# Combine phase: token layer norm moved to hardware batch statistics on the vector engine and a scale-and-shift on the scalar engine

A Trainium2 kernel in raw Bass, reviewed for correctness before it was run.

## The reference

~~~python
import numpy as np
import jax
import jax.numpy as jnp
def _softmax(x, axis=-1):
    return jax.nn.softmax(x, axis=axis)
def _gelu(x):
    return jax.nn.gelu(x, approximate=True)
def _silu(x):
    return jax.nn.silu(x)
def _sigmoid(x):
    return jax.nn.sigmoid(x)
def _layernorm(x, axis=-1, eps=1e-5):
    m = jnp.mean(x, axis=axis, keepdims=True)
    v = jnp.var(x, axis=axis, keepdims=True)
    return (x - m) / jnp.sqrt(v + eps)
def _scatter_add(tgt, idx, src, axis=0):
    return tgt.at[idx].add(src)
def _segment_sum(src, seg, n):
    return jax.ops.segment_sum(src, seg, n)
kernel_name = 'mk_metaformer_d1_conv_nhwc128_9d13c5'
def setup_inputs(seed: int = 0):
    np.random.seed(seed)
    _w = jnp.asarray
    def _rec_inputs():
        import jax
        import jax.numpy as jnp
        _gk = jax.random.key(seed)
        x = -0.0003929 + 0.9999 * jax.random.normal(jax.random.fold_in(_gk, 1), (4, 256, 128, 128), jnp.float32)
        return x
    x = _rec_inputs()
    def _L0_conv_setup():
        import jax, jax.numpy as jnp
        import numpy as np
        C = 256
        NH = 16
        HD = C // NH
        H = 128
        W = 128
        N = 4
        D = float(np.sqrt(C))
        def _conv1x1(w, x):
            return jnp.einsum('oc,nchw->nohw', w, x)
        key = jax.random.key(seed)
        ks = jax.random.split(key, 12)
        u = lambda k, s: jax.random.uniform(k, s, jnp.float32, 0.1, 0.9)
        nrm = lambda k, s: jax.random.normal(k, s, jnp.float32) * 0.02
        return {'x': jax.random.normal(ks[0], (N, C, H, W), jnp.float32), 'wq': nrm(ks[1], (C, C)), 'wk': nrm(ks[2], (C, C)), 'wv': nrm(ks[3], (C, C)), 'wo': nrm(ks[4], (C, C)), 'rq': u(ks[5], (NH, HD, W, W)), 'rk': u(ks[6], (NH, HD, W, W)), 'rv': u(ks[7], (NH, HD, W, W)), 'Gq': u(ks[8], (NH, 1, 1, 1)), 'Gk': u(ks[9], (NH, 1, 1, 1)), 'Gv1': u(ks[10], (NH, 1, 1, 1)), 'Gv2': u(ks[11], (NH, 1, 1, 1))}
    _L0_conv_all = _L0_conv_setup()
    _L0_conv_in = {k: v for k, v in _L0_conv_all.items() if k in ('wq', 'wk', 'wv', 'wo', 'rq', 'rk', 'rv', 'Gq', 'Gk', 'Gv1', 'Gv2', )}
    del _L0_conv_all
    def _L0_ffn_setup():
        import jax, jax.numpy as jnp
        import numpy as np
        B, S, D, E, H, O, K = (512, 2048, 128, 64, 512, 128, 8)
        key = jax.random.key(seed)
        k0, k1, k2, k3 = jax.random.split(key, 4)
        x = jax.random.normal(k0, (B, S, D), dtype=jnp.float32)
        gate_w = jax.random.normal(k1, (E, D), dtype=jnp.float32) * (1.0 / np.sqrt(D))
        gate_b = jnp.zeros((E,), dtype=jnp.float32)
        weight1 = jax.random.uniform(k2, (E, D + 1, H), dtype=jnp.float32, minval=-1.0, maxval=1.0) * (1.0 / np.sqrt(D + 1))
        weight2 = jax.random.uniform(k3, (E, H + 1, O), dtype=jnp.float32, minval=-1.0, maxval=1.0) * (1.0 / np.sqrt(H + 1))
        return {'x': x, 'gate_w': gate_w, 'gate_b': gate_b, 'weight1': weight1, 'weight2': weight2}
    _L0_ffn_all = _L0_ffn_setup()
    _L0_ffn_in = {k: v for k, v in _L0_ffn_all.items() if k in ('gate_w', 'gate_b', 'weight1', 'weight2', )}
    del _L0_ffn_all
    return {
        "x": x,
        "L0_conv_wq": _L0_conv_in["wq"],
        "L0_conv_wk": _L0_conv_in["wk"],
        "L0_conv_wv": _L0_conv_in["wv"],
        "L0_conv_wo": _L0_conv_in["wo"],
        "L0_conv_rq": _L0_conv_in["rq"],
        "L0_conv_rk": _L0_conv_in["rk"],
        "L0_conv_rv": _L0_conv_in["rv"],
        "L0_conv_Gq": _L0_conv_in["Gq"],
        "L0_conv_Gk": _L0_conv_in["Gk"],
        "L0_conv_Gv1": _L0_conv_in["Gv1"],
        "L0_conv_Gv2": _L0_conv_in["Gv2"],
        "L0_ffn_gate_w": _L0_ffn_in["gate_w"],
        "L0_ffn_gate_b": _L0_ffn_in["gate_b"],
        "L0_ffn_weight1": _L0_ffn_in["weight1"],
        "L0_ffn_weight2": _L0_ffn_in["weight2"],
    }
def reference(x, L0_conv_wq, L0_conv_wk, L0_conv_wv, L0_conv_wo, L0_conv_rq, L0_conv_rk, L0_conv_rv, L0_conv_Gq, L0_conv_Gk, L0_conv_Gv1, L0_conv_Gv2, L0_ffn_gate_w, L0_ffn_gate_b, L0_ffn_weight1, L0_ffn_weight2):
    import jax
    import jax.numpy as jnp
    def _L0_conv_ref(x, wq, wk, wv, wo, rq, rk, rv, Gq, Gk, Gv1, Gv2):
        import jax, jax.numpy as jnp
        import numpy as np
        C = 256
        NH = 16
        HD = C // NH
        H = 128
        W = 128
        N = 4
        D = float(np.sqrt(C))
        def _conv1x1(w, x):
            return jnp.einsum('oc,nchw->nohw', w, x)
        n = x.shape[0]
        q = _conv1x1(wq, x).reshape(n, NH, HD, H, W)
        k = _conv1x1(wk, x).reshape(n, NH, HD, H, W)
        v = _conv1x1(wv, x).reshape(n, NH, HD, H, W)
        qk = jnp.einsum('nhcij,nhciw->nhijw', q, k) / D
        qrq = jnp.einsum('nhcij,chjw->nhijw', q, rq) / D
        krk = jnp.einsum('nhcij,chjw->nhijw', k, rk) / D
        weight = jax.nn.softmax(qk + Gq * qrq + Gk * krk, axis=3)
        out = jnp.einsum('nhijw,nhciw->nhcij', weight, Gv1 * v) + jnp.einsum('nhijw,chjw->nhcij', weight, Gv2 * rv)
        out = out.reshape(n, C, H, W)
        return _conv1x1(wo, out)
    def _L0_ffn_ref(x, gate_w, gate_b, weight1, weight2):
        import jax, jax.numpy as jnp
        import numpy as np
        B, S, D, E, H, O, K = (512, 2048, 128, 64, 512, 128, 8)
        Bn, Sn, Dn = x.shape
        logits = jnp.einsum('bsd,ed->bse', x, gate_w) + gate_b
        probs = jax.nn.softmax(logits, axis=1)
        vals, idx = jax.lax.top_k(probs.transpose(0, 2, 1), K)
        topv = vals.transpose(0, 2, 1)
        topi = idx.transpose(0, 2, 1)
        flat_idx = topi.reshape(Bn, K * E)
        gathered = jnp.take_along_axis(x, flat_idx[:, :, None], axis=1)
        gathered = gathered.reshape(Bn, K, E, Dn)
        pooled = jnp.einsum('bked,bke->bed', gathered, topv)
        ones = jnp.ones((E, Bn, 1), dtype=x.dtype)
        h = jnp.concatenate([pooled.transpose(1, 0, 2), ones], axis=-1)
        h = jax.nn.gelu(jnp.einsum('ebd,edh->ebh', h, weight1), approximate=False)
        h = jnp.concatenate([h, ones], axis=-1)
        out = jnp.einsum('ebh,eho->ebo', h, weight2)
        out = out.transpose(1, 0, 2)
        weighted = jnp.einsum('beo,bke->bkeo', out, topv).reshape(Bn, K * E, O)
        outputs = jnp.zeros((Bn, Sn, O), dtype=x.dtype)
        outputs = outputs.at[jnp.arange(Bn)[:, None], flat_idx].add(weighted)
        return outputs
    def _gn(v, G=32, eps=1e-5):
        B_, H_, W_, C_ = v.shape
        g = v.reshape(B_, H_, W_, G, C_ // G)
        m = jnp.mean(g, axis=(1, 2, 4), keepdims=True)
        s = jnp.var(g, axis=(1, 2, 4), keepdims=True)
        return ((g - m) / jnp.sqrt(s + eps)).reshape(v.shape)
    def _ln_c(v, eps=1e-6):
        m = jnp.mean(v, axis=-1, keepdims=True)
        s = jnp.var(v, axis=-1, keepdims=True)
        return (v - m) / jnp.sqrt(s + eps)
    def _ln_t(v, eps=1e-5):
        m = jnp.mean(v, axis=-1, keepdims=True)
        s = jnp.var(v, axis=-1, keepdims=True)
        return (v - m) / jnp.sqrt(s + eps)
    def _to_tokens(v):
        B_, H_, W_, C_ = v.shape
        return v.reshape(B_, H_ * W_, C_)
    def _from_tokens(t, like):
        return t.reshape(like.shape)
    x = x + _L0_conv_ref(_ln_c(x), L0_conv_wq, L0_conv_wk, L0_conv_wv, L0_conv_wo, L0_conv_rq, L0_conv_rk, L0_conv_rv, L0_conv_Gq, L0_conv_Gk, L0_conv_Gv1, L0_conv_Gv2)
    t = _to_tokens(x)
    t = t + _L0_ffn_ref(_ln_t(t), L0_ffn_gate_w, L0_ffn_gate_b, L0_ffn_weight1, L0_ffn_weight2)
    x = _from_tokens(t, x)
    return x
_drawn_inputs = setup_inputs
def setup_inputs(seed=0):
    import zlib
    import numpy as np
    out = dict(_drawn_inputs(seed))
    spreads = {'L0_ffn_gate_b': (0.0, 0.1)}
    factors = {'L0_conv_wq': 8.0,
     'L0_conv_wk': 8.0,
     'L0_conv_wv': 8.0,
     'L0_conv_rq': 8.0,
     'L0_conv_rk': 8.0,
     'L0_conv_rv': 8.0,
     'L0_conv_Gq': 8.0,
     'L0_conv_Gk': 8.0,
     'L0_conv_Gv1': 8.0,
     'L0_ffn_gate_w': 8.0,
     'L0_ffn_weight1': 8.0,
     'L0_ffn_weight2': 8.0}
    for name, (base, spread) in spreads.items():
        noise = np.random.default_rng([zlib.crc32(name.encode()), seed]).standard_normal(out[name].shape)
        drawn = base * np.exp(spread * noise) if base else spread * noise
        out[name] = jnp.asarray(drawn.astype(out[name].dtype))
    for name, factor in factors.items():
        out[name] = (out[name] * factor).astype(out[name].dtype)
    return out
~~~

## The kernel before

This version passed the check below.

Parts that the change does not touch are left out, as marked.

~~~python
from contextlib import ExitStack
import concourse.bass as bass
from concourse import mybir
P = 128
ALU = mybir.AluOpType
ACT = mybir.ActivationFunctionType
BF16 = mybir.dt.bfloat16
F32 = mybir.dt.float32
U32 = mybir.dt.uint32
AX_X = mybir.AxisListType.X
N, C, H, W = 4, 256, 128, 128
NH = 16
HD = C // NH
PIX = H * W
CHALF = C // P
EXPERTS, TOPK, HID = 64, 8, 512
CONV_EPS, TOKEN_EPS = 1e-6, 1e-5
ROOT = float(C) ** -0.25
BANK = 512
LARGEST = 3.4e38
class Scope:
    def __init__(self, nc, ctx, phase):
        self.nc, self.ctx, self.phase = nc, ctx, phase
    def sb(self, name, shape, dt=F32):
        return self.ctx.enter_context(self.nc.sbuf_tensor(f"{self.phase}_{name}", shape, dt))
    def ps(self, name, shape, dt=F32):
        return self.ctx.enter_context(self.nc.psum_tensor(f"{self.phase}_{name}", shape, dt))
    def sem(self, name):
        return self.ctx.enter_context(self.nc.semaphore(f"{self.phase}_{name}"))
# ... lines 30 to 34 left out
def prepare(nc, d):
    with ExitStack() as ctx:
# ... lines 37 to 87 left out
        def _(dve):
# ... lines 89 to 93 left out
            for a in range(CHALF):
                dve.tensor_scalar(w_in[:, 2, a], w_in[:, 2, a], gain_v[:, a:a + 1], None, ALU.mult).then_inc(w_scaled, 1)
            for m in range(2):
                dve.tensor_scalar(w_in[:, m], w_in[:, m], ROOT, None, ALU.mult).then_inc(w_scaled, 1)
            dve.tensor_scalar(gain_r[:, :], gain_r[:, :], ROOT, None, ALU.mult).then_inc(w_scaled, 1)
            for b in range(8):
                m, a = b // 2, b % 2
# ... lines 101 to 135 left out
ROWS = 8
CHUNK = ROWS * W
NCHUNK = N * PIX // CHUNK
GROUPS = CHALF * ROWS
G = 4
PAIR = 2
class LayerNorm:
    TICKS = 8
    def __init__(self, s, eps):
# ... lines 145 to 148 left out
        self.tick, self.squared, self.rooted = s.sem("ln_tick"), s.sem("ln_squared"), s.sem("ln_rooted")
    def mean_of(self, dve, x, k):
        tick, base = self.tick, self.TICKS * k
        dve.tensor_reduce(self.t[:, :], x, AX_X, ALU.add).then_inc(tick, 1)
        dve.wait_ge(tick, base + 1)
        dve.tensor_scalar(self.mean[:, :], self.t[:, :], -1.0 / W, None, ALU.mult).then_inc(tick, 1)
    def centre(self, dve, x, k):
        tick, base = self.tick, self.TICKS * k
        dve.wait_ge(tick, base + 2)
        return dve.tensor_tensor(self.xc[:, :, :], x, self.mean[:, :].unsqueeze(2).broadcast_to([P, GROUPS, W]), ALU.add)
    def square(self, act, centred, count):
        act.wait_ge(centred, count)
        act.activation(self.sq[:, :, :], self.xc[:, :, :], ACT.Square).then_inc(self.squared, 1)
    def variance(self, dve, k):
        tick, base = self.tick, self.TICKS * k
        dve.wait_ge(self.squared, k + 1)
        dve.tensor_reduce(self.t[:, :], self.sq[:, :, :], AX_X, ALU.add).then_inc(tick, 1)
        dve.wait_ge(tick, base + 3)
        dve.tensor_scalar(self.var[:, :], self.t[:, :], 1.0 / W, self.eps, ALU.mult, ALU.add).then_inc(tick, 1)
    def root(self, act, k):
        act.wait_ge(self.tick, self.TICKS * k + 4)
        act.activation(self.std[:, :], self.var[:, :], ACT.Sqrt).then_inc(self.rooted, 1)
    def scale(self, dve, out, k):
        tick, base = self.tick, self.TICKS * k
        dve.wait_ge(self.rooted, k + 1)
        dve.reciprocal(self.inv[:, :], self.std[:, :]).then_inc(tick, 1)
        dve.wait_ge(tick, base + 5)
        dve.tensor_tensor(self.t[:, :], self.inv[:, :], self.inv[:, :], ALU.mult).then_inc(tick, 1)
        dve.wait_ge(tick, base + 6)
        dve.scalar_tensor_tensor(out=self.t[:, :], in0=self.t[:, :], scalar=-0.5, in1=self.var[:, :], op0=ALU.mult, op1=ALU.mult).then_inc(tick, 1)
        dve.wait_ge(tick, base + 7)
        dve.scalar_tensor_tensor(out=self.inv[:, :], in0=self.t[:, :], scalar=1.5, in1=self.inv[:, :], op0=ALU.add, op1=ALU.mult).then_inc(tick, 1)
        dve.wait_ge(tick, base + 8)
        return dve.tensor_tensor(out, self.xc[:, :, :], self.inv[:, :].unsqueeze(2).broadcast_to([P, GROUPS, W]), ALU.mult)
# ... lines 183 to 190 left out
def project(nc, d):
    with ExitStack() as ctx:
        s = Scope(nc, ctx, "proj")
        TILES = 8
# ... lines 195 to 213 left out
        def _(sp):
# ... lines 215 to 219 left out
            with sp.Fori(0, N) as n:
                with sp.Fori(0, H // ROWS // 2) as i:
                    for u in range(2):
                        k = n * (H // ROWS) + i * 2 + u
                        sp.wait_ge(centred, k + 1)
                        for a in range(CHALF):
                            sp.dma_start(x[u][:, a * ROWS:(a + 1) * ROWS, :].rearrange("c i w -> c (i w)"),
                                         x_in[bass.ds(n, 1), :, a, bass.ds((i * 2 + u) * CHUNK, CHUNK)].rearrange("n c x -> (n c) x")).then_inc(x_loaded[u], 16)
        @block.vector
        def _(dve):
            dve.sem_inc(v_done, 8)
            def body(k, u, first, last):
                def normalise(m, v):
                    dve.wait_ge(x_loaded[v], 16 * m + 32 - 16 * v)
                    ln.mean_of(dve, x[v][:, :, :], m)
                    ln.centre(dve, x[v][:, :, :], m).then_inc(centred, 1)
                    ln.variance(dve, m)
                    dve.wait_ge(v_done, 4 * m + 4)
                    ln.scale(dve, xn[v][:, :, :].rearrange("c a (i w) -> c (a i) w", w=W), m).then_inc(xn_ready, 1)
                if first:
                    normalise(0, 0)
# ... lines 241 to 244 left out
        def _(act):
# ... lines 246 to 250 left out
            def body(k, u, first, last):
# ... lines 252 to 257 left out
                def store(m, v):
                    act.wait_ge(qk_read, TILES * m + TILES + 4)
                    act.dma_start(d["qk"][:, bass.ds(m * CHUNK, CHUNK)].rearrange("(t o) x -> o t x", t=4), qk_out[v][:, :, :]).then_inc(stored[v], 16)
                    act.wait_ge(v_read, 4 * m + 8)
                    act.dma_start(d["v_t"][:, :, bass.ds(m * ROWS, ROWS), :].rearrange("h w i c -> w h (i c)"),
                                  v_out[v][:, :, :, :].rearrange("w h i c -> w h (i c)")).then_inc(v_stored[v], 16)
                if first:
                    ln.square(act, centred, 3)
                    ln.root(act, 0)
                act.wait_ge(stored[u], 8 * k - 8 * u + 16)
                for j in range(TILES):
# ... lines 269 to 274 left out
                    if j == 2 and not last:
                        ln.square(act, centred, k + 4)
                    if j == 4:
                        value(0)
                        value(1)
                    if j == 5 and not last:
                        ln.root(act, k + 1)
                value(2)
                value(3)
# ... lines 284 to 311 left out
IU = 64
HU = H // IU
UPH = N * HU
UNITS = NH * UPH
BUFS = 4
JG = W // G
JB = BANK // IU
ROUNDS = 2 * JG // JB
PR = 8
PIECES = IU // PR
HR = PR // 2
HALVES = IU // HR
FILLS = IU // 16
HROWS = IU // 2
JT = JG // 2
STORES_G = JG // JT
STORES_R = W // JT
QUARTERS = JG // JB
TURN = 6 * BUFS
def attend(nc, d):
    with ExitStack() as ctx:
# ... lines 333 to 335 left out
        qk = [s.sb(f"qk{b}", [P, IU // PAIR, JG, PAIR]) for b in range(2)]
        own = [s.sb(f"own{b}", [P, 2, ROWS // PAIR, W, PAIR]) for b in range(2)]
        rv = s.sb("rv", [P, W, HD])
        vt = [s.sb(f"vt{a}", [P, HROWS, HD]) for a in range(2)]
# ... lines 340 to 351 left out
        rel_done, own_done, rel_read, begun, added = (s.sem(n) for n in ("rel_done", "own_done", "rel_read", "begun", "added"))
        exped, summed, inverted, normed = (s.sem(n) for n in ("exped", "summed", "inverted", "normed"))
        v_done, r_done, v_read, r_read = (s.sem(n) for n in ("v_done", "r_done", "v_read", "r_read"))
        cleared = s.sem("cleared")
# ... lines 356 to 358 left out
        def row_of(p, r):
            return HROWS * (p // (PIECES // 2)) + ROWS * (2 * (p % 2) + r // HR) + HR * (p % (PIECES // 2) // 2) + r % HR
        def piece(tile, p):
            first = row_of(p, 0) - row_of(p, 0) % (2 * ROWS)
            at = HR * (p % (PIECES // 2) // 2)
            if len(tile.shape) == 2:
                return tile[:, first:first + 2 * ROWS].rearrange("w (x r) -> w x r", x=2)[:, :, at:at + HR]
            return tile[:, first:first + 2 * ROWS, :].rearrange("w (x r) j -> w x r j", x=2)[:, :, at:at + HR, :]
        def later(eng, semaphore, value):
            if not (isinstance(value, int) and value <= 0):
# ... lines 369 to 578 left out
        def _(act):
# ... lines 580 to 587 left out
            def exp_half(u, v, p):
                act.wait_ge(added, HALVES * u + p + 1)
                for r in range(HR):
                    i = row_of(p // 2, p % 2 * HR + r)
                    last = act.activation(scores[v % BUFS][:, i, :], scores[v % BUFS][:, i, :], ACT.Exp, bias=negmax[v % BUFS][:, i:i + 1], scale=-1.0)
                last.then_inc(exped, 1)
            def read_r(u, b):
# ... lines 595 to 620 left out
        def _(dve):
            def sums_of(u, v, k):
                dve.wait_ge(exped, HALVES * u + 2 * k + 2)
                dve.tensor_reduce(piece(total[v], k), piece(scores[v], k), AX_X, ALU.add).then_inc(summed, 1)
                dve.wait_ge(summed, PIECES * u + k + 1)
                dve.reciprocal(piece(inverse[v], k), piece(total[v], k)).then_inc(inverted, 1)
            def read_v(u, b):
                dve.wait_ge(v_done, FILLS * u + b + 1)
# ... lines 629 to 631 left out
            def add_and_largest(u, v, p):
                dve.wait_ge(own_done, PIECES * u + p + 1)
                if p == 0:
                    dve.wait_ge(rel_read, ROUNDS * u + ROUNDS)
                dve.sem_inc(begun, 1)
                for r in range(PR):
                    i = row_of(p, r)
                    last = dve.tensor_tensor_reduce(out=scores[v][:, i, :], in0=ps[:, 2 * (p % 2) + r // HR, (r % HR) * W:(r % HR + 1) * W], in1=scores[v][:, i, :],
                                                    scale=-1.0, scalar=LARGEST, op0=ALU.add, op1=ALU.min, accum_out=negmax[v][:, i:i + 1])
                    if r % HR == HR - 1:
                        last.then_inc(added, 1)
            BEHIND = 2
# ... lines 644 to 662 left out
        def _(pool):
            def scale_relative(h, a):
                part = slice(a * JB, (a + 1) * JB)
                pool.wait_ge(rs_loaded[a], 128 * h + 128)
                pool.wait_ge(gain_loaded, 128 * h + 128)
                pool.tensor_tensor(rs[:, part, :], rs[:, part, :], gain[:, :].unsqueeze(2).broadcast_to([P, JB, W]), ALU.mult).then_inc(rs_ready[a], 1)
            def normalise(u, v, p):
                pool.wait_ge(inverted, PIECES * u + p + 1)
                pool.tensor_tensor(piece(scores[v], p), piece(scores[v], p), piece(inverse[v], p).unsqueeze(3).broadcast_to([P, 2, HR, W]),
                                   ALU.mult).then_inc(normed, 1)
            def head(h, last):
                for k in range(UPH):
                    for p in range(PIECES):
                        if k == UPH - 2 and not last and p % 2 == 1:
                            scale_relative(h + 1, p // 2)
                        normalise(UPH * h + k, k % BUFS, p)
            for a in range(QUARTERS):
                scale_relative(0, a)
            with pool.Fori(0, NH - 1) as h:
                head(h, False)
            head(NH - 1, True)
def combine(nc, d):
    with ExitStack() as ctx:
        s = Scope(nc, ctx, "comb")
        PER = H // ROWS
        sum_v = [s.sb(f"sum_v{u}", [P, CHALF, CHUNK]) for u in range(2)]
        sum_r = [s.sb(f"sum_r{u}", [P, CHALF, STORES_R, ROWS, JT]) for u in range(2)]
        x = [s.sb(f"x{u}", [P, CHALF, CHUNK]) for u in range(2)]
        att = [s.sb(f"att{u}", [P, CHALF, CHUNK]) for u in range(2)]
        x1 = [s.sb(f"x1{u}", [P, CHALF, CHUNK]) for u in range(2)]
        tn = [s.sb(f"tn{u}", [P, GROUPS, W]) for u in range(2)]
        tnt = s.sb("tnt", [P, 4, BANK])
        logits = s.sb("logits", [P, P, H])
        wo = s.sb("wo", [P, CHALF, C])
        gate = s.sb("gate", [EXPERTS, W])
        gate_t = s.sb("gate_t", [P, EXPERTS])
        gate_b = s.sb("gate_b", [P, 1])
        ident = s.sb("ident", [P, P])
        top = s.sb("top", [P, TOPK])
        top_at = s.sb("top_at", [P, TOPK], U32)
        neg = s.sb("neg", [P, 1])
        expsum = s.sb("expsum", [P, 1])
        y_ps = s.ps("y_ps", [P, 4, BANK])
        t_ps = s.ps("t_ps", [P, 2, BANK])
        l_ps = s.ps("l_ps", [P, 2, BANK])
        ln = LayerNorm(s, TOKEN_EPS)
        consts_loaded, ident_zero, ident_ready, gate_turned, gate_ready = (s.sem(n) for n in ("consts_loaded", "ident_zero", "ident_ready", "gate_turned", "gate_ready"))
        loaded = [s.sem(f"loaded{u}") for u in range(2)]
        att_ready, y_done, x1_ready, centred, tn_ready = (s.sem(n) for n in ("att_ready", "y_done", "x1_ready", "centred", "tn_ready"))
        turned, tnt_ready, l_done, l_ready = (s.sem(n) for n in ("turned", "tnt_ready", "l_done", "l_ready"))
        x1_stored = [s.sem(f"x1_stored{u}") for u in range(2)]
        cleared, topped, found, negated, summed, cand_stored = (s.sem(n) for n in ("cleared", "topped", "found", "negated", "summed", "cand_stored"))
        block = ctx.enter_context(nc.Block())
        x_in, x1_out = (d[n].rearrange("n (a c) i w -> n c a (i w)", a=CHALF) for n in ("x", "out"))
        DMAS = 2 + 2 + 2
        def images(eng, body, after=None):
            with eng.Fori(0, N) as n:
                body(n * PER, 0, 0)
                body(n * PER + 1, 1, 1)
                with eng.Fori(1, PER // 2 - 1) as i:
                    for u in range(2):
                        body(n * PER + 2 * i + u, u, 2)
                body(n * PER + PER - 2, 0, PER - 2)
                body(n * PER + PER - 1, 1, PER - 1)
                if after:
                    after(n)
        @block.sync
        def _(sp):
            sp.dma_start(wo[:, :, :], d["w_t"][3].rearrange("(a c) o -> c a o", a=CHALF)).then_inc(consts_loaded, 16)
            sp.dma_start(gate[:, :], d["gate_w"]).then_inc(consts_loaded, 16)
            for a in range(CHALF):
                sp.dma_start(gate_b[a * EXPERTS:(a + 1) * EXPERTS, :], d["gate_b"].rearrange("(e z) -> e z", z=1)).then_inc(consts_loaded, 16)
            with sp.Fori(0, N) as n:
                with sp.Fori(0, PER // 2) as i:
                    for u in range(2):
                        at = 2 * i + u
                        k = n * PER + at
                        sp.wait_ge(att_ready, 2 * k + 2)
                        for a in range(CHALF):
                            sp.dma_start(sum_v[u][:, a, :], d["att_v"].rearrange("n (a c) x -> n a c x", a=CHALF)[bass.ds(n, 1), a, :, bass.ds(at * CHUNK, CHUNK)]
                                         .rearrange("n c x -> (n c) x")).then_inc(loaded[u], 16)
                            sp.dma_start(sum_r[u][:, a].rearrange("c g i j -> c g (i j)"),
                                         d["att_r"].rearrange("n (a c) g i j -> n a c g (i j)", a=CHALF)[bass.ds(n, 1), a, :, :, bass.ds(at * ROWS * JT, ROWS * JT)]
                                         .rearrange("n c g x -> (n c) g x")).then_inc(loaded[u], 16)
                        sp.wait_ge(x1_ready, 4 * k + 4)
                        for a in range(CHALF):
                            sp.dma_start(x[u][:, a, :], x_in[bass.ds(n, 1), :, a, bass.ds(at * CHUNK, CHUNK)]
                                         .rearrange("n c x -> (n c) x")).then_inc(loaded[u], 16)
        @block.gpsimd
        def _(pool):
            make_identity(pool, ident, ident_zero, ident_ready)
            pool.sem_inc(att_ready, 4)
            with pool.Fori(0, N * PER // 2) as i:
                for u in range(2):
                    k = 2 * i + u
                    pool.wait_ge(loaded[u], i * 16 * DMAS + 16 * DMAS)
                    pool.wait_ge(y_done, 4 * k + 4)
                    for a in range(CHALF):
                        pool.tensor_tensor(att[u][:, a, :].rearrange("c (i g j) -> c i g j", i=ROWS, g=STORES_R),
                                           sum_v[u][:, a, :].rearrange("c (i g j) -> c i g j", i=ROWS, g=STORES_R),
                                           sum_r[u][:, a].rearrange("c g i j -> c i g j"), ALU.add).then_inc(att_ready, 1)
        @block.tensor
        def _(pe):
            pe.sem_inc(y_done, 8)
            pe.wait_ge(ident_ready, 1)
            pe.wait_ge(consts_loaded, 64)
            pe.transpose(t_ps[:, 0, 0:EXPERTS], gate[:, :], ident[0:EXPERTS, 0:EXPERTS]).then_inc(gate_turned, 1)
            pe.wait_ge(gate_ready, 1)
            def project_out(k, u):
                pe.wait_ge(att_ready, 2 * k + 6)
                for b in range(4):
                    sub, o = b // 2, b % 2
                    pe.wait_ge(x1_ready, 4 * k + b + 5)
                    for a in range(CHALF):
                        last = pe.matmul(y_ps[:, b], wo[:, a, o * P:(o + 1) * P], att[u][:, a, sub * BANK:(sub + 1) * BANK],
                                         start=a == 0, stop=a == CHALF - 1)
                    last.then_inc(y_done, 1)
            def body(k, u, place):
                if place == 0:
                    project_out(k, 0)
                    project_out(k + 1, 1)
                if place < PER - 2:
                    project_out(k + 2, u)
                pe.wait_ge(tn_ready, k + 1)
                for q in range(4):
                    pe.wait_ge(tnt_ready, 4 * k + q + 1)
                    a, rows = q // 2, range(4 * (q % 2), 4 * (q % 2) + 4)
                    for r, i in enumerate(rows):
                        last = pe.transpose(t_ps[:, q % 2, r * P:(r + 1) * P], tn[u][:, a * ROWS + i, :], ident[:, :])
                    last.then_inc(turned, 1)
                pe.wait_ge(tnt_ready, 4 * k + 6)
                for sub in range(2):
                    pe.wait_ge(l_ready, 2 * k + sub + 1)
                    for a in range(CHALF):
                        last = pe.matmul(l_ps[a * EXPERTS:(a + 1) * EXPERTS, sub], gate_t[:, :], tnt[:, 2 * a + sub, :], start=True, stop=True,
                                         tile_position=(0, a * EXPERTS))
                    last.then_inc(l_done, 1)
            images(pe, body)
        @block.vector
        def _(dve):
            dve.sem_inc(x1_ready, 8)
            dve.wait_ge(gate_turned, 1)
            dve.tensor_copy(gate_t[:, :], t_ps[:, 0, 0:EXPERTS]).then_inc(gate_ready, 1)
            def residual(k, u, half_k):
                for b in range(4):
                    sub, o = b // 2, b % 2
                    dve.wait_ge(y_done, 4 * k + b + 9)
                    if b == 0:
                        dve.wait_ge(loaded[u], 8 * DMAS * k - 8 * DMAS * u + 16 * DMAS)
                        dve.wait_ge(x1_stored[u], 16 * k - 16 * u + 32)
                    at = slice(sub * BANK, (sub + 1) * BANK)
                    dve.tensor_tensor(x1[u][:, o, at], y_ps[:, b], x[u][:, o, at], ALU.add).then_inc(x1_ready, 1)
            def body(k, u, place):
                if place == 0:
                    residual(k, 0, 0)
                dve.wait_ge(x1_ready, 4 * k + 12)
                rows = x1[u][:, :, :].rearrange("c a (i w) -> c (a i) w", w=W)
                ln.mean_of(dve, rows, k)
                ln.centre(dve, rows, k).then_inc(centred, 1)
                if place < PER - 1:
                    residual(k + 1, 1 - u, 0)
                ln.variance(dve, k)
                dve.wait_ge(turned, 4 * k + 4)
                ln.scale(dve, tn[u][:, :, :], k).then_inc(tn_ready, 1)
            def best(n):
                dve.wait_ge(l_ready, 2 * PER * n + 2 * PER + 2)
                dve.wait_ge(cand_stored, 48 * n + 48)
                dve.memset(neg[:, :], 0.0).then_inc(cleared, 1)
                every = logits[:, :, :].rearrange("p c i -> p (c i)")
                dve.max(top[:, :], every).then_inc(topped, 1)
                dve.wait_ge(cleared, n + 1)
                dve.wait_ge(topped, n + 1)
                dve.tensor_scalar(neg[:, :], top[:, 0:1], -1.0, None, ALU.mult).then_inc(negated, 1)
                dve.max_index(top_at[:, :], top[:, :], every).then_inc(found, 1)
            images(dve, body, best)
        @block.scalar
        def _(act):
            act.sem_inc(turned, 8)
            act.sem_inc(tnt_ready, 2)
            act.sem_inc(l_ready, 2)
            act.sem_inc(cand_stored, 48)
            for u in range(2):
                act.sem_inc(x1_stored[u], 32)
            act.wait_ge(consts_loaded, 64)
            def keep(k):
                for sub in range(2):
                    act.wait_ge(l_done, 2 * k + sub + 3)
                    row = (k % PER) * ROWS + 4 * sub
                    act.activation(logits[:, :, bass.ds(row, 4)].rearrange("p c i -> p i c"), l_ps[:, sub].rearrange("p (i c) -> p i c", i=4),
                                   ACT.Identity, bias=gate_b[:, :]).then_inc(l_ready, 1)
            def body(k, u, place):
                ln.square(act, centred, k + 1)
                if place:
                    keep(k - 1)
                ln.root(act, k)
                for a in range(CHALF):
                    act.dma_start(x1_out[bass.ds(k // PER, 1), :, a, bass.ds((k % PER) * CHUNK, CHUNK)].rearrange("n c x -> (n c) x"),
                                  x1[u][:, a, :]).then_inc(x1_stored[u], 16)
                for q in range(4):
                    act.wait_ge(turned, 4 * k + q + 9)
                    if q == 0:
                        act.wait_ge(l_done, 2 * k + 2)
                    act.activation(tnt[:, q], t_ps[:, q % 2], ACT.Copy).then_inc(tnt_ready, 1)
                if place == PER - 1:
                    keep(k)
            def exponentials(n):
                act.wait_ge(negated, n + 1)
                act.wait_ge(found, n + 1)
                every = logits[:, :, :].rearrange("p c i -> p (c i)")
                act.activation(every, every, ACT.Exp, bias=neg[:, :], accum_out=expsum[:, :]).then_inc(summed, 1)
                act.wait_ge(summed, n + 1)
                for name, tile in (("cand", top), ("cand_at", top_at), ("cand_sum", expsum)):
                    act.dma_start(d[name][bass.ds(n, 1)].rearrange("n p k -> (n p) k"), tile[:, :]).then_inc(cand_stored, 16)
            act.sem_inc(l_done, 2)
            images(act, body, exponentials)
            act.wait_ge(cand_stored, 48 * N + 48)
            for u in range(2):
                act.wait_ge(x1_stored[u], 32 * (N * PER // 2 + 1))
SLOTS = N * TOPK // 2
COLS = TOPK // 2
TOKENS = N * C * H
SKIP = 2 * TOKENS
def experts(nc, d):
    with ExitStack() as ctx:
        s = Scope(nc, ctx, "exp")
        GE = 8
        HC = HID // P
        cand = s.sb("cand", [EXPERTS, N, 2 * TOPK])
        cand_at = s.sb("cand_at", [EXPERTS, N, 2 * TOPK], U32)
        cand_sum = s.sb("cand_sum", [EXPERTS, N, 2])
        cand_tok = s.sb("cand_tok", [EXPERTS, N, 2 * TOPK])
        order = s.sb("order", [EXPERTS, 2 * TOPK])
        best = s.sb("best", [EXPERTS, N, TOPK])
        best_at = s.sb("best_at", [EXPERTS, N, TOPK], U32)
        best_pos = s.sb("best_pos", [EXPERTS, N, TOPK])
        same = s.sb("same", [EXPERTS, N, TOPK, 2 * TOPK])
        token = s.sb("token", [EXPERTS, N, TOPK])
        off = s.sb("off", [EXPERTS, N, 2 + TOPK])
        expo = s.sb("expo", [EXPERTS, N, 2 + TOPK])
        z = s.sb("z", [EXPERTS, N, 2])
        zsum, zinv = s.sb("zsum", [EXPERTS, N]), s.sb("zinv", [EXPERTS, N])
        prob = s.sb("prob", [EXPERTS, N, TOPK])
        weight = s.sb("weight", [P, SLOTS])
        index = s.sb("index", [P, SLOTS])
        index_u = s.sb("index_u", [P, SLOTS], U32)
        dup, index_w, index_wu = s.sb("dup", [P, SLOTS]), s.sb("index_w", [P, SLOTS]), s.sb("index_wu", [P, SLOTS], U32)
        rows = s.sb("rows", [P, SLOTS, W])
        tn = s.sb("tn", [P, SLOTS, W])
        weighted = s.sb("weighted", [P, SLOTS, W])
        result = s.sb("result", [P, SLOTS, W])
# ... lines 913 to 931 left out
        o_ps = [s.ps("o_ps", [P, BANK]), p_ps]
        ln = LayerNorm(s, TOKEN_EPS)
        names = ("loaded", "tick", "ident_zero", "ident_ready", "consts", "offs", "expd", "indexed", "gathered", "centred", "scaled", "pooled_done", "pooled_ready",
                 "bias_turned", "bias_ready", "spread_ready", "index_turned", "index_copied", "group_ready", "hid_done", "hid_biased",
                 "hid_ready", "out_done", "out_ready", "out_turned", "weighted_ready", "equal_ready", "summed", "result_ready", "scattered")
# ... lines 937 to 941 left out
        def _(sp):
# ... lines 943 to 949 left out
            sp.dma_start(b2[:, :], d["weight2"][:, HID, :]).then_inc(m["loaded"], 16)
            sp.sem_inc(m["out_done"], 2)
            with sp.Fori(0, EXPERTS // GE // 2) as i:
                for u in range(2):
# ... lines 954 to 957 left out
        def _(pool):
# ... lines 959 to 971 left out
            for c in range(SLOTS):
                pool.indirect_dma_start(out=rows[:, c, :], out_offset=None, in_=table,
                                        in_offset=bass.IndirectOffsetOnAxis(ap=index_u[:, c:c + 1], axis=0)).then_inc(m["gathered"], 16)
            for n in range(N):
# ... lines 976 to 981 left out
        def _(dve):
# ... lines 983 to 996 left out
            for n in range(N):
                for a in range(2):
                    at = slice(a * TOPK, (a + 1) * TOPK)
                    done(dve.tensor_scalar(cand_tok[:, n, at], cand_tok[:, n, at], float((n * CHALF + a) * P * H), None, ALU.add))
            done(dve.tensor_copy(best_pos[:, :, :], best_at[:, :, :]))
            for n in range(N):
                shape = [EXPERTS, TOPK, 2 * TOPK]
                done(dve.tensor_tensor(same[:, n], best_pos[:, n, :].unsqueeze(2).broadcast_to(shape), order[:, :].unsqueeze(1).broadcast_to(shape), ALU.is_equal))
                done(dve.tensor_tensor(same[:, n], same[:, n], cand_tok[:, n, :].unsqueeze(1).broadcast_to(shape), ALU.mult))
            done(dve.tensor_reduce(token[:, :, :], same[:, :, :, :], AX_X, ALU.add))
            for k in range(2):
                done(dve.tensor_copy(index[k * EXPERTS:(k + 1) * EXPERTS, :], token[:, :, k::2].rearrange("e n q -> e (n q)")))
            dve.tensor_copy(index_u[:, :], index[:, :]).then_inc(m["indexed"], 1)
            dve.tensor_copy(spread[:, :, :], index[:, :].unsqueeze(2).broadcast_to([P, SLOTS, P])).then_inc(m["spread_ready"], 1)
            dve.wait_ge(m["expd"], 1)
            done(dve.tensor_tensor(z[:, :, :], expo[:, :, 0:2], cand_sum[:, :, :], ALU.mult))
            done(dve.tensor_reduce(zsum[:, :], z[:, :, :], AX_X, ALU.add))
            done(dve.reciprocal(zinv[:, :], zsum[:, :]))
            done(dve.tensor_tensor(prob[:, :, :], expo[:, :, 2:], zinv[:, :].unsqueeze(2).broadcast_to([EXPERTS, N, TOPK]), ALU.mult))
            for k in range(2):
                done(dve.tensor_copy(weight[k * EXPERTS:(k + 1) * EXPERTS, :], prob[:, :, k::2].rearrange("e n q -> e (n q)")))
# ... lines 1018 to 1021 left out
            dve.wait_ge(m["gathered"], 16 * SLOTS)
            ln.mean_of(dve, rows[:, :, :], 0)
            ln.centre(dve, rows[:, :, :], 0).then_inc(m["centred"], 1)
            ln.variance(dve, 0)
            done(ln.scale(dve, tn[:, :, :], 0))
            dve.tensor_tensor(tn[:, :, :], tn[:, :, :], weight[:, :].unsqueeze(2).broadcast_to([P, SLOTS, W]), ALU.mult).then_inc(m["scaled"], 1)
            dve.wait_ge(m["pooled_done"], 1)
            done(dve.tensor_copy(pooled[:, :, :].rearrange("x e n -> x n e"), p_ps[:, 0:N * EXPERTS].rearrange("x (n e) -> x n e", n=N)))
            dve.wait_ge(m["bias_ready"], 1)
            def give(g, u):
                dve.wait_ge(m["hid_done"], g + 1)
                dve.tensor_copy(pooled_g[u][:, :, :], pooled[:, bass.ds(g * GE, GE), :]).then_inc(m["group_ready"], 1)
            def bias(g, u):
                dve.wait_ge(m["hid_done"], g + 3)
                dve.tensor_tensor(hid_in[u][:, :, :], h_ps[u][:, 0:GE * HC * N].rearrange("p (c n) -> p c n", n=N),
                                  b1_t[:, bass.ds(g * GE, GE), :].rearrange("p e c -> p (e c)").unsqueeze(2).broadcast_to([P, GE * HC, N]), ALU.add).then_inc(m["hid_biased"], 1)
            def finish(g, u):
                dve.wait_ge(m["out_done"], g + 3)
                for k in range(2):
                    last = dve.tensor_tensor(out_t[:, :, k, bass.ds(g * GE, GE)].rearrange("o n e -> o e n"), o_ps[u][:, 0:GE * N].rearrange("o (e n) -> o e n", n=N),
                                             b2_t[:, bass.ds(g * GE, GE)].unsqueeze(2).broadcast_to([P, GE, N]), ALU.add)
                last.then_inc(m["out_ready"], 1)
            for c in range(SLOTS // 4):
# ... lines 1045 to 1048 left out
            for n in range(N):
# ... lines 1050 to 1053 left out
                done(last)
                done(dve.tensor_tensor(first_only[:, :, :], equal[:, n * COLS:(n + 1) * COLS, :], earlier[:, :, :], ALU.mult))
                done(dve.tensor_reduce(dup[:, n * COLS:(n + 1) * COLS], first_only[:, :, :], AX_X, ALU.add))
            done(dve.tensor_scalar(dup[:, :], dup[:, :], 0.0, float(SKIP), ALU.is_gt, ALU.mult))
            done(dve.tensor_tensor(index_w[:, :], index[:, :], dup[:, :], ALU.add))
            done(dve.tensor_copy(index_wu[:, :], index_w[:, :]))
            GROUPS_E = EXPERTS // GE
            give(0, 0)
            give(1, 1)
            with dve.Fori(0, GROUPS_E // 2 - 1) as i:
                for u in range(2):
                    bias(2 * i + u, u)
                    give(2 * i + u + 2, u)
                    finish(2 * i + u, u)
            for u in range(2):
                bias(GROUPS_E - 2 + u, u)
                finish(GROUPS_E - 2 + u, u)
            for n in range(N):
                dve.wait_ge(m["out_turned"], n + 1)
                dve.tensor_tensor(weighted[:, n * COLS:(n + 1) * COLS, :], a_ps[:, n, 0:P].unsqueeze(1).broadcast_to([P, COLS, W]),
                                  weight[:, n * COLS:(n + 1) * COLS].unsqueeze(2).broadcast_to([P, COLS, W]), ALU.mult).then_inc(m["weighted_ready"], 1)
            for n in range(N):
                dve.wait_ge(m["summed"], n + 1)
                dve.tensor_tensor(result[:, n * COLS:(n + 1) * COLS, :], a_ps[:, n, :].rearrange("p (c x) -> p c x", c=COLS), rows[:, n * COLS:(n + 1) * COLS, :],
                                  ALU.add).then_inc(m["result_ready"], 1)
        @block.scalar
        def _(act):
            act.wait_ge(m["offs"], 3)
            act.activation(expo[:, :, :], off[:, :, :], ACT.Exp).then_inc(m["expd"], 1)
            ln.square(act, m["centred"], 1)
            ln.root(act, 0)
            with act.Fori(0, EXPERTS // GE // 2) as i:
                for u in range(2):
# ... lines 1087 to 1089 left out
        def _(pe):
            pe.sem_inc(m["hid_done"], 2)
            pe.wait_ge(m["ident_ready"], 1)
            pe.wait_ge(m["loaded"], 16 * 8)
# ... lines 1094 to 1104 left out
            for n in range(N):
                for q in range(COLS):
                    last = pe.matmul(p_ps[:, n * EXPERTS:(n + 1) * EXPERTS], tn[:, n * COLS + q, :], fold[:, :], start=q == 0, stop=q == COLS - 1)
            last.then_inc(m["pooled_done"], 1)
            def hidden(g, u):
# ... lines 1110 to 1138 left out
PHASES = (prepare, project, attend, combine, experts)
def build(nc, d, phases=PHASES):
    def scratch(name, shape, dt=F32):
        d[name] = nc.dram_tensor(name, shape, dt, kind="Internal").ap()
# ... lines 1143 to 1154 left out
_INS = ["x", "L0_conv_wq", "L0_conv_wk", "L0_conv_wv", "L0_conv_wo", "L0_conv_rq", "L0_conv_rk", "L0_conv_rv",
        "L0_conv_Gq", "L0_conv_Gk", "L0_conv_Gv1", "L0_conv_Gv2",
        "L0_ffn_gate_w", "L0_ffn_gate_b", "L0_ffn_weight1", "L0_ffn_weight2"]
def kernel(**inputs):
# ... lines 1159 to 1164 left out
    for name in _INS:
# ... lines 1166 to 1168 left out
        d[short] = nc.dram_tensor(f"in_{name}_dram", a.shape, _mybir.dt.from_np(a.dtype), kind="ExternalInput").ap()
    d["out"] = nc.dram_tensor("out_0_dram", (N, C, H, W), F32, kind="ExternalOutput").ap()
# ... lines 1171 to 1174 left out
~~~

## The change

The token layer norm in `combine` took several full-size vector passes (sum, centre, sum of squares, scale) and one full-size square on the scalar engine. The new version runs `bn_stats` on two interleaved rows at a time, so that the even and odd statistics are those of the two rows. It builds `inv` and `shift = -mean * inv` on small `[P, GROUPS]` tiles, and the scalar engine then writes `tn` as `x1 * inv + shift` in one pass. The large centred and squared tiles disappear, and `tn_ready` now belongs to the scalar engine with a head start of two.

~~~diff
--- before.py
+++ after.py
@@ -704,12 +704,15 @@
         expsum = s.sb("expsum", [P, 1])
         y_ps = s.ps("y_ps", [P, 4, BANK])
         t_ps = s.ps("t_ps", [P, 2, BANK])
         l_ps = s.ps("l_ps", [P, 2, BANK])
-        ln = LayerNorm(s, TOKEN_EPS)
+        stats = s.sb("stats", [P, GROUPS // 2, 2, 3])
+        var, std, inv, square, shift = (s.sb(n, [P, GROUPS]) for n in ("var", "std", "inv", "square", "shift"))
         consts_loaded, ident_zero, ident_ready, gate_turned, gate_ready = (s.sem(n) for n in ("consts_loaded", "ident_zero", "ident_ready", "gate_turned", "gate_ready"))
         loaded = [s.sem(f"loaded{u}") for u in range(2)]
-        att_ready, y_done, x1_ready, centred, tn_ready = (s.sem(n) for n in ("att_ready", "y_done", "x1_ready", "centred", "tn_ready"))
+        att_ready, y_done, x1_ready, tn_ready = (s.sem(n) for n in ("att_ready", "y_done", "x1_ready", "tn_ready"))
+        measured, var_ready, rooted, inverted, squared, corrected, refined, shifted = (
+            s.sem(n) for n in ("measured", "var_ready", "rooted", "inverted", "squared", "corrected", "refined", "shifted"))
         turned, tnt_ready, l_done, l_ready = (s.sem(n) for n in ("turned", "tnt_ready", "l_done", "l_ready"))
         x1_stored = [s.sem(f"x1_stored{u}") for u in range(2)]
         cleared, topped, found, negated, summed, cand_stored = (s.sem(n) for n in ("cleared", "topped", "found", "negated", "summed", "cand_stored"))
         block = ctx.enter_context(nc.Block())
@@ -782,9 +785,9 @@
                     project_out(k, 0)
                     project_out(k + 1, 1)
                 if place < PER - 2:
                     project_out(k + 2, u)
-                pe.wait_ge(tn_ready, k + 1)
+                pe.wait_ge(tn_ready, k + 3)
                 for q in range(4):
                     pe.wait_ge(tnt_ready, 4 * k + q + 1)
                     a, rows = q // 2, range(4 * (q % 2), 4 * (q % 2) + 4)
                     for r, i in enumerate(rows):
@@ -809,22 +812,35 @@
                     dve.wait_ge(y_done, 4 * k + b + 9)
                     if b == 0:
                         dve.wait_ge(loaded[u], 8 * DMAS * k - 8 * DMAS * u + 16 * DMAS)
                         dve.wait_ge(x1_stored[u], 16 * k - 16 * u + 32)
+                        dve.wait_ge(tn_ready, k + 1)
                     at = slice(sub * BANK, (sub + 1) * BANK)
                     dve.tensor_tensor(x1[u][:, o, at], y_ps[:, b], x[u][:, o, at], ALU.add).then_inc(x1_ready, 1)
             def body(k, u, place):
                 if place == 0:
                     residual(k, 0, 0)
                 dve.wait_ge(x1_ready, 4 * k + 12)
-                rows = x1[u][:, :, :].rearrange("c a (i w) -> c (a i) w", w=W)
-                ln.mean_of(dve, rows, k)
-                ln.centre(dve, rows, k).then_inc(centred, 1)
+                rows = x1[u][:, :, :].rearrange("c a (b r w) -> c (a b) w r", r=2, w=W)
+                for g in range(GROUPS // 2):
+                    last = dve.bn_stats(stats[:, g].rearrange("c r m -> c (r m)"), rows[:, g])
+                last.then_inc(measured, 1)
+                dve.wait_ge(measured, k + 1)
+                dve.tensor_scalar(var[:, :].rearrange("c (g r) -> c g r", r=2), stats[:, :, :, 2], 1.0 / W, TOKEN_EPS, ALU.mult, ALU.add).then_inc(var_ready, 1)
                 if place < PER - 1:
                     residual(k + 1, 1 - u, 0)
-                ln.variance(dve, k)
-                dve.wait_ge(turned, 4 * k + 4)
-                ln.scale(dve, tn[u][:, :, :], k).then_inc(tn_ready, 1)
+                dve.wait_ge(rooted, k + 1)
+                dve.wait_ge(tn_ready, k + 2)
+                dve.reciprocal(inv[:, :], std[:, :]).then_inc(inverted, 1)
+                dve.wait_ge(inverted, k + 1)
+                dve.tensor_tensor(square[:, :], inv[:, :], inv[:, :], ALU.mult).then_inc(squared, 1)
+                dve.wait_ge(squared, k + 1)
+                dve.scalar_tensor_tensor(out=square[:, :], in0=square[:, :], scalar=-0.5, in1=var[:, :], op0=ALU.mult, op1=ALU.mult).then_inc(corrected, 1)
+                dve.wait_ge(corrected, k + 1)
+                dve.scalar_tensor_tensor(out=inv[:, :], in0=square[:, :], scalar=1.5, in1=inv[:, :], op0=ALU.add, op1=ALU.mult).then_inc(refined, 1)
+                dve.wait_ge(refined, k + 1)
+                dve.scalar_tensor_tensor(out=shift[:, :].rearrange("c (g r) -> c g r", r=2), in0=stats[:, :, :, 1], scalar=-1.0,
+                                         in1=inv[:, :].rearrange("c (g r) -> c g r", r=2), op0=ALU.mult, op1=ALU.mult).then_inc(shifted, 1)
             def best(n):
                 dve.wait_ge(l_ready, 2 * PER * n + 2 * PER + 2)
                 dve.wait_ge(cand_stored, 48 * n + 48)
                 dve.memset(neg[:, :], 0.0).then_inc(cleared, 1)
@@ -838,8 +854,9 @@
         @block.scalar
         def _(act):
             act.sem_inc(turned, 8)
             act.sem_inc(tnt_ready, 2)
+            act.sem_inc(tn_ready, 2)
             act.sem_inc(l_ready, 2)
             act.sem_inc(cand_stored, 48)
             for u in range(2):
                 act.sem_inc(x1_stored[u], 32)
@@ -850,15 +867,21 @@
                     row = (k % PER) * ROWS + 4 * sub
                     act.activation(logits[:, :, bass.ds(row, 4)].rearrange("p c i -> p i c"), l_ps[:, sub].rearrange("p (i c) -> p i c", i=4),
                                    ACT.Identity, bias=gate_b[:, :]).then_inc(l_ready, 1)
             def body(k, u, place):
-                ln.square(act, centred, k + 1)
                 if place:
                     keep(k - 1)
-                ln.root(act, k)
+                act.wait_ge(var_ready, k + 1)
+                act.activation(std[:, :], var[:, :], ACT.Sqrt).then_inc(rooted, 1)
                 for a in range(CHALF):
                     act.dma_start(x1_out[bass.ds(k // PER, 1), :, a, bass.ds((k % PER) * CHUNK, CHUNK)].rearrange("n c x -> (n c) x"),
                                   x1[u][:, a, :]).then_inc(x1_stored[u], 16)
+                act.wait_ge(shifted, k + 1)
+                act.wait_ge(turned, 4 * k + 4)
+                for r in range(GROUPS):
+                    last = act.activation(tn[u][:, r, :], x1[u][:, r // ROWS, (r % ROWS) * W:(r % ROWS + 1) * W], ACT.Identity,
+                                          bias=shift[:, r:r + 1], scale=inv[:, r:r + 1])
+                last.then_inc(tn_ready, 1)
                 for q in range(4):
                     act.wait_ge(turned, 4 * k + q + 9)
                     if q == 0:
                         act.wait_ge(l_done, 2 * k + 2)
~~~

## The check

The check is the build for the chip, then a run in the instruction-level simulator with its race detector on. The run must end, and the outputs must be finite and agree with the reference within bounds. The ways it can end:

A. it passes
B. a data race: two accesses to the same memory (SBUF, PSUM or DRAM) that nothing orders, a PSUM bank conflict among them
C. a semaphore race: a wait that different increments can meet, or an increment or clear that is not ordered with a wait and can change what the wait sees
D. deadlock or hang: instructions wait on each other for ever, whether the build finds the cycle, the simulator stops, or the run times out
E. NaN or inf turns up in an output or on the way
F. wrong values: finite, but they differ from the reference by more than the check allows
G. a read of memory that was never written or still holds another tile's data, or an access out of bounds
H. the build refuses the kernel: no space, an operand or instruction that the hardware rules do not allow, or a check of the builder such as low-precision accumulation
I. the chip stops the program with an error

## The review, before the run

**`tn_ready`.** It starts at 2 (`act.sem_inc(tn_ready, 2)`) and gains one per scalar body, so it is k+3 after body k. Only the scalar engine increments it.
- The tensor engine's `pe.wait_ge(tn_ready, k + 3)` means this chunk's `tn` is written.
- `residual(k)` waits for k+1, so the normalise of k-2, the last scalar reader of `x1[u]`, is done. `x1_stored[u]` still covers the store.
- The vector body waits for k+2 before `reciprocal`, so the normalise of k-1 no longer reads `inv` or `shift`.

**`tn[u]`.** The scalar engine waits `turned >= 4 * k + 4`. With the initial 8 and four per chunk, that is all four groups of transposes of chunk k-2. It had already seen 4k+8 in body k-1. Safe.

**Small tiles.**
- `var` is rewritten only after the vector engine has waited for `rooted` and `corrected` of the previous chunk.
- `std` is rewritten after the scalar engine saw `shifted`, which follows `reciprocal`.
- The vector engine's own read-after-write steps each have a wait: `measured`, `inverted`, `squared`, `corrected`, `refined`. Its read of `var` is ordered through `rooted`.
- One increment on the last `bn_stats` and one on the last of the 16 activations suffice, because each engine completes in order. `exp_half` already relies on that.

**Least trusted place: `stats`.** The `shift` instruction of chunk k reads `stats[:, :, :, 1]`. Inside an image, the next vector instruction is `bn_stats` of chunk k+1, which writes `stats[:, 0]`. Only `x1_ready` at 4k+16 lies between, and the earlier `residual(k+1)` already met it.

This is a write after read on one in-order engine with no semaphore. The Trainium skill's "VectorE: DVE Perf Modes" says the next op does not start until the pipe empties, and its stale-data warning concerns reads after writes. The reader has therefore consumed its input before the writer stores. A detector that demands a completion wait here too would report it.

**Deadlock.**
- `project_out(k+2)` in tensor body k needs `residual(k+1)`. The vector engine runs that in body k before it waits on `rooted`.
- That residual needs `tn_ready` k+2, from scalar body k-1. That body needs `shifted` k, from vector body k-1.
- Scalar body k starts with `keep(k-1)`, which needs tensor body k-1. That needs `residual(k)` and the normalise of k-1, both earlier.
- At an image start, the `tn_ready` wait in `residual(k)` needs only the normalise of k-2. At an image end, `keep(k)` runs before `best` needs `l_ready`.
- At k=0 the waits for 1 and 2 are met by the initial 2, which is added before the scalar engine's first wait. No cycle.

**Layout.** `"c a (b r w) -> c (a b) w r"` gives a=2, b=4, r=2. Strides 1024 and 256 merge into eight groups. `rows[:, g]` streams w outer and r inner, so even elements are row 2g and odd elements row 2g+1, 128 each. The flat index 2g+r equals a*8+i, matching `x1[u][:, r // ROWS, ...]` and `tn[u][:, r, :]`.

**`bn_stats` contract.** The code expects (count, mean, count × variance) per parity, which makes `1.0 / W` the right factor. It also assumes the builder takes a `[P, 128, 2]` input as one 256-element stream. Nothing else shown uses this instruction, so this is the second doubt. All six outputs are written.

**Scalar operands.** The Trainium skill's "ScalarE: Activation LUTs" allows `[128,1]` pointers for both scale and bias. `keep` already uses a bias pointer with `Identity`.

**Numerics.** `x * inv - mean * inv` differs from the centred form by a few fp32 roundings. The Newton step on `inv` is unchanged. A flip of the eighth and ninth token needs an almost exact tie.

**Space and names.** `xc` and `sq`, 8 KiB per partition each, go away, and the new tiles take about 0.5 KiB. No use of `ln` or `centred` remains in `combine`. PSUM use is unchanged.

Chances: A 73%, B 12%, C 2%, D 2%, E 1%, F 4%, G 1%, H 5%, I 0%.

Forecast: A

## The result

The version failed with a data race.

~~~text
RaceCondition: Single-core race (core 0)
WRITE(comb_stats) without proper synchronization with prior op READ(comb_stats) which is DVE instruction #19879, but this WRITE is only synchronized with DVE instructions through #19878.
Prior Instruction I-29771 : DVE TensorScalarPtr wait:S[comb_refined]>=R[DVE_tmp_29703] out=[dt.float32@comb_shift_set:[[16, 128], [1, 16]]] in=[dt.float32@comb_stats_set+1:[[48, 128], [3, 16]], -1, dt.float32@comb_inv_set:[[16, 128], [1, 16]]] op0=AluOpType.mult reverse0=False op1=AluOpType.mult reverse1=False apply_transpose=False is_tensor_scalar_addr=False is_scalar_tensor_tensor=True is_tensor_tensor_scan=False negate_second_output=False  update:S[comb_shifted]++1
Current Instruction I-29773 : DVE BNStats wait:S[comb_x1_ready]>=R[DVE_tmp_29757] out=[dt.float32@comb_stats_set:[[48, 128], [1, 6]]] in=[dt.float32@comb_x11_set:[[2048, 128], [1, 128], [128, 2]]] 
~~~

## The repair

A later version passed the same check. Against the failing version:

~~~diff
--- before.py
+++ after.py
@@ -834,18 +834,19 @@
                 dve.wait_ge(inverted, k + 1)
                 dve.tensor_tensor(square[:, :], inv[:, :], inv[:, :], ALU.mult).then_inc(squared, 1)
                 dve.wait_ge(squared, k + 1)
                 dve.scalar_tensor_tensor(out=square[:, :], in0=square[:, :], scalar=-0.5, in1=var[:, :], op0=ALU.mult, op1=ALU.mult).then_inc(corrected, 1)
                 dve.wait_ge(corrected, k + 1)
                 dve.scalar_tensor_tensor(out=inv[:, :], in0=square[:, :], scalar=1.5, in1=inv[:, :], op0=ALU.add, op1=ALU.mult).then_inc(refined, 1)
                 dve.wait_ge(refined, k + 1)
                 dve.scalar_tensor_tensor(out=shift[:, :].rearrange("c (g r) -> c g r", r=2), in0=stats[:, :, :, 1], scalar=-1.0,
                                          in1=inv[:, :].rearrange("c (g r) -> c g r", r=2), op0=ALU.mult, op1=ALU.mult).then_inc(shifted, 1)
+                dve.wait_ge(shifted, k + 1)
             def best(n):
                 dve.wait_ge(l_ready, 2 * PER * n + 2 * PER + 2)
                 dve.wait_ge(cand_stored, 48 * n + 48)
                 dve.memset(neg[:, :], 0.0).then_inc(cleared, 1)
                 every = logits[:, :, :].rearrange("p c i -> p (c i)")
                 dve.max(top[:, :], every).then_inc(topped, 1)
                 dve.wait_ge(cleared, n + 1)
                 dve.wait_ge(topped, n + 1)
                 dve.tensor_scalar(neg[:, :], top[:, 0:1], -1.0, None, ALU.mult).then_inc(negated, 1)
~~~

## Why

The fault is a write after read on `stats`, between two vector instructions of consecutive chunks.

The last vector instruction of `body` for chunk k computes `shift` with `in0=stats[:, :, :, 1]` and increments `shifted`. In the failing version only the scalar engine waits on that semaphore, in `act.wait_ge(shifted, k + 1)`. The vector engine never does.

Inside an image, the vector engine then goes to chunk k+1. Its only wait before the first `bn_stats` is `dve.wait_ge(x1_ready, 4 * k + 12)`, which for chunk k+1 means 4k + 16. `x1_ready` starts at 8 and gains four per residual, so `residual(k + 1, ...)` brings it to 8 + 4(k + 2) = 4k + 16. That residual ran in body k, before `reciprocal`. The wait therefore says nothing about the `shift` instruction, which came later.

The first `bn_stats` writes `stats[:, 0]`, six values per partition. The `shift` instruction reads element 1 of each group of three, two of those values among them. The message shows exactly this pair: a prior instruction reading `comb_stats_set+1` and updating `S[comb_shifted]`, and a `BNStats` with `out=[dt.float32@comb_stats_set:[[48, 128], [1, 6]]]` that waits on `comb_x1_ready`. Its input is `comb_x11_set`, so the writer is an odd chunk.

The read is #19879 and the write is ordered only through #19878. The wait on `refined` covers the instruction just before `shift`, so #19878 is most likely that refinement of `inv`; this is an inference from code order.

At an image end the pair is ordered. `best` waits for `l_ready` at 2·PER·(n + 1) + 2. The last two of those increments come from `keep(k)`, which the scalar engine runs after its wait on `shifted`. With PER = 16, that leaves 15 unordered chunk boundaries in each image.

The version before had a similar pair without the fault. `scale` read `xc`, and `centre` of the next chunk wrote it. Between them stood the waits on `tick` for `base + 1` and `base + 2`, which cover the completion of vector instructions issued after `scale`. With `bn_stats` the first instruction of a chunk writes the shared tile itself, so no such wait stands in between.

The repair is the one added line, `dve.wait_ge(shifted, k + 1)`, at the end of `body`. `shifted` gains one per chunk, so the wait is met only when the `shift` of chunk k has completed. All eight `bn_stats` of chunk k+1 come after it in program order. This adds a real completion order, so it cures the race rather than hiding it, and the version passed the same check. The repair changes nothing else, so the layout, the `bn_stats` format, the numerics and the `tn_ready` counts of the change stand as written.

## On a chip

Nothing shown settles whether the chip would go wrong here. The Trainium skill's "VectorE: DVE Perf Modes" page calls the flush between vector operations no data-visibility fence and says an operation that is not held starts earlier, and by its rule this `bn_stats` is not held because every tile starts at partition 0. Its measured stale data, however, are reads after writes, so damage to the 16-element read of `stats` is neither measured nor ruled out by the page.

## The review in hindsight

The review found the exact pair, named `stats` as the least trusted place, and still chose A with 12% on B. The step that went wrong is the inference "The reader has therefore consumed its input before the writer stores." The sentence after it, that a detector demanding a completion wait here would report the pair, was right.

The forecast took program order on one engine to satisfy the check, and rested that on the pipeline drain. The same skill page adds that an operation which is not held starts earlier, and that the drain is not a fence.

The code had a hint about the check itself. In `best`, `dve.wait_ge(cleared, n + 1)` stands between a `memset` of `neg` and a `tensor_scalar` that overwrites `neg`. That is an output hazard on one engine, guarded by its own semaphore in a kernel that passed. The review's own list of small tiles credits the reuse of `var` to waits such as `corrected`. Asking the same of `stats` shows that its last reader signals `shifted` and that no `dve.wait_ge(shifted, ...)` exists.

Its count that `x1_ready` at 4k+16 was already met was correct, and it proved the wait useless as an order.

## What to carry to other kernels

For each tile that one engine rewrites on the next trip, find the last reader's semaphore and check that the writer's engine waits on it, or on an event that can itself come only after that reader's completion, before the write. Program order on one engine did not satisfy this race detector, even for a write after a read. Look hardest where a change makes the first instruction of a trip write a tile that the last instruction of the previous trip reads. A wait that an earlier instruction has already satisfied orders nothing that was issued after that instruction.
